# A change to a kernel

A Trainium2 kernel in raw Bass. Each change is traced through the code before it is run; then its result is given, and at the end why.

## The inputs

From the reference program:

~~~python
kernel_name = 'mk_flamingo_gated_d1_seqx_r4_4a5adc'
~~~

The reference program's inputs, by name, type and shape:

~~~text
x: float32 [32, 128, 1024]
ctx_4096: float32 [32, 128, 1024]
g_xattn: float32 [1]
g_ffn: float32 [1]
L0_xattn_Wq: float32 [1024, 1024]
L0_xattn_bq: float32 [1024]
L0_xattn_Wk: float32 [1024, 256]
L0_xattn_bk: float32 [256]
L0_xattn_Wv: float32 [1024, 256]
L0_xattn_bv: float32 [256]
L0_xattn_Wo: float32 [1024, 1024]
L0_xattn_bo: float32 [1024]
L0_ffn_weight: float32 [1024, 1024]
L0_ffn_bias: float32 [1024]
L0_ffn_lora_A: float32 [3, 16, 1024]
L0_ffn_lora_B: float32 [3, 1024, 16]
L0_ffn_lora_start_indices: int32 [4]
~~~

## The kernel

This version passes the check below. Parts that the changes do not touch are left out, as marked.

~~~python
from contextlib import ExitStack
import concourse.bass as bass
from concourse import mybir
F32 = mybir.dt.float32
F32R = mybir.dt.float32r
I32 = mybir.dt.int32
ALU = mybir.AluOpType
ACT = mybir.ActivationFunctionType
AX_X = mybir.AxisListType.X
P = 128
BATCHES = 32
EMBED = 1024
KC = EMBED // P
NUM_KV = 8
GROUPS = 4
DH = 32
KVD = NUM_KV * DH
HALF = EMBED // 2
UNITS = 8
SCALE = float(DH) ** -0.5
EPS = 1e-5
ADAPTERS = 3
RANK = 16
LR = ADAPTERS * RANK
LO_ROW = 64
STACK = LO_ROW + LR
DMA = 16
TERMS = 3
GROUP_MM = KC * TERMS
class Batch:
    def __init__(self, offset, pair=0):
        self.n = pair * 2 + offset if not isinstance(pair, int) else 2 * pair + offset
        self.par = offset % 2
        self.earlier = pair + offset // 2
        self.pair, self.offset = pair, offset
    def __add__(self, k):
        return Batch(self.offset + k, self.pair)
    def exists(self):
        return not isinstance(self.n, int) or 0 <= self.n < BATCHES
    def at(self, n):
        return isinstance(self.n, int) and self.n == n
def need(engine, semaphore, count):
    if not isinstance(count, int) or count > 0:
        engine.wait_ge(semaphore, count)
def unit_of(a, s):
    return (a, s) if s >= 0 else (a + (-1), s + UNITS)
def flat(t):
    return t.rearrange("p a b -> p (a b)") if len(t.shape) == 3 else t.rearrange("p a b c -> p (a b c)")
class Shared:
    def __init__(self, nc, ctx, x, at_dram):
        def sb(name, shape, dt=F32):
            return ctx.enter_context(nc.sbuf_tensor(name, shape, dt))
        def sem(name):
            return ctx.enter_context(nc.semaphore(name))
# ... lines 55 to 71 left out
        self.bank = [ctx.enter_context(nc.psum_tensor(f"bank{i}", [P, HALF], F32)) for i in range(8)]
        self.o_ps = self.bank[0:2]
        self.at_stored = [sem(f"at_stored{i}") for i in range(2)]
# ... lines 75 to 82 left out
    def wo_stage(self, w):
        return (self.raw_c + self.raw_x)[w % 4]
    def wo_part(self, w, t):
        k = 2 * (w % 4)
        return self.wos[w // 4][t][:, k:k + 2, :]
    def load_at(self, sp, b):
        need(sp, self.at_lo, b.n - 1)
        need(sp, self.at_stored[b.par], (b.earlier + 1) * DMA)
        sp.dma_start(self.raw_c[b.par][:, :], self.at_dram[b.n]).then_inc(self.at_loaded[b.par], DMA)
    def load_x_in(self, sp, b):
        need(sp, self.x1_ready, b.n * 2 - 2)
        sp.dma_start(self.raw_x[b.par][:, :], self.x[b.n]).then_inc(self.x_in_loaded[b.par], DMA)
    def high_at(self, act, b):
        need(act, self.at_loaded[b.par], (b.earlier + 1) * DMA)
        need(act, self.o_done, b.n * 2 - 2)
        self.nc.scalar.activation(flat(self.atT[b.par][0][:, :, :]), self.raw_c[b.par][:, :],
                                  ACT.Copy).then_inc(self.at_hi, 1)
    def low_at(self, engine, ops, b):
        need(engine, self.at_hi, b.n + 1)
        hi, lo = (flat(t[:, :, :]) for t in self.atT[b.par])
        ops.tensor_tensor(lo, self.raw_c[b.par][:, :], hi, ALU.subtract).then_inc(self.at_lo, 1)
    def bias_x(self, pool, b):
        need(pool, self.x_in_loaded[b.par], (b.earlier + 1) * DMA)
        t = self.raw_x[b.par][:, :]
        self.nc.gpsimd.tensor_tensor(t, t, self.bo_row[:, :], ALU.add).then_inc(self.x_biased, 1)
    def out_matmul(self, b, g, r):
        k, term = divmod(r, TERMS)
        return self.nc.tensor.matmul(self.o_ps[g][:, :], self.atT[b.par][term // 2][:, k, :],
                                     self.wos[g][term % 2][:, k, :], start=(r == 0), stop=(r == GROUP_MM - 1))
def attention_phase(nc, shared, x, x_t, ctx_in, g_xattn, g_ffn, wq, bq, wk, bk, wv, bv, wo, bo, starts, at_dram):
    with ExitStack() as ctx:
        def sb(name, shape, dt=F32):
            return ctx.enter_context(nc.sbuf_tensor(name, shape, dt))
        def sem(name):
            return ctx.enter_context(nc.semaphore(name))
# ... lines 118 to 123 left out
        moments_dram = nc.dram_tensor("moments", (BATCHES, P, 2), F32).ap()
# ... lines 125 to 161 left out
        at_stored = shared.at_stored
# ... lines 163 to 180 left out
        PARTS = {"c": 2, "x": 2, "q": 4, "k": 2}
        def count(kind, b, part):
            return b.n * PARTS[kind] + part + 1
        def context_slots(a, lows):
            return (0, 2) if a.at(-2) else (4, 5) if lows else (1, 4)
        X_SLOTS = (6, 7)
        CENTRE_SLOT, SCALE_SLOT = 0, 4
        def centre_slot(a):
            return SCALE_SLOT if a.at(-2) else 3 if a.at(-1) or a.at(0) else CENTRE_SLOT
        def stats_slot(a):
            return 6 if a.at(-2) else 5 if a.at(-1) else 2
        def raw_part(part):
            return slice(part * HALF, (part + 1) * HALF)
        def left_bank(kind, b, part):
            if kind == "q":
                return (qT_by_act, qT_by_dve)[part % 2], b.n * 2 + part // 2 + 1
            if kind == "p":
                return probsT_ready[part % 2], b.n * 4 + part // 2 + 1
            return (kD_by_act, kD_by_dve)[part], b.n + 1
        def fills(a):
            return [(None, None), (None, ("q", a, 2)), (None, ("q", a, 3)), (("k", a + 1, 0), None),
                    (None, ("k", a + 1, 1)), (None, ("q", a + 1, 0)),
                    (("q", a + 1, 1), None), (None, None)]
        def fill_in(a, s, late):
            if s < 0:
                a, s = a + (-1), s + UNITS
            f = fills(a)[s][late]
            return f if f is not None and f[1].exists() else None
        PLACES = [(s, step) for s in range(UNITS) for step in range(3) if step or s in (3, 6)]
        def turn_bank(s, step):
            return turn_ps[PLACES.index((s % UNITS, step)) % len(turn_ps)]
# ... lines 212 to 227 left out
        def group_of(a, m):
            i, r = divmod(m, GROUP_MM)
            return (a + 1, i + 1, r) if i < 2 else (a + 2, 0, r)
        def mm_bank(b, g):
            return mm_ps[(b.par + g) % 2]
        KV_STAGES = KC // 2
        STAGES = 3 * KV_STAGES
        SPLITS = {(-2, 0): [0], (-2, 1): [1], (-2, 2): [2], (-2, 3): [3], (-2, 5): [4], (-2, 6): [5],
# ... lines 236 to 238 left out
        def stage_count(w):
            return 2 * DMA + DMA * (w // 4)
        def stage_parts(w):
            k = 2 * (w % KV_STAGES)
            g = w // KV_STAGES
            hi, lo = (t[:, k:k + 2, :] if g == 0 else t[:, k:k + 2, (g - 1) * HALF:g * HALF]
                      for t in (wqs if g else wkv))
            return stage_tiles[w % 4].rearrange("p (k n) -> p k n", k=2), hi, lo
        def stages_in(a, s):
            return SPLITS.get((a.n, s), []) if isinstance(a.n, int) else []
        def twice(keys):
            return keys[:, :].rearrange("p (g d) -> p g d", d=DH).unsqueeze(2).broadcast_to(
                [P, NUM_KV, 2, DH])
        loop_pairs = 14
        before = [Batch(a) for a in (-2, -1, 0)]
        after = [Batch(a) for a in range(2 * loop_pairs + 1, BATCHES + 1)]
        def late_slot(a, s):
            return (a.n - 30) * UNITS + s if isinstance(a.n, int) and a.n >= 30 else None
        WO_HI, AT_HI, AT_LO, BIAS_X = (1, 2, 3, 4, 5, 6, 7, 8), (9, 11), (10, 12), (13, 14)
        BO_SLOT = BIAS_X[0] - 1
        OUT_MM, MM_PER_SLOT = 10, 6
        def split_in(a, s, behind):
            t = late_slot(a, s)
            return WO_HI.index(t - behind) if t is not None and t - behind in WO_HI else None
        def iterations(engine, body, first=before[1:]):
            for a in first:
                body(a)
            with engine.Fori(0, loop_pairs) as pair:
                body(Batch(1, pair))
                body(Batch(2, pair))
            for a in after:
                body(a)
        block = ctx.enter_context(nc.Block())
        @block.sync
        def _(sp):
# ... lines 274 to 277 left out
            def load_c(b):
                if b.exists():
                    need(sp, lo_ready["c"], (b + (-2)).n * 2 + 2)
                    sp.dma_start(c_raw[b.par][:, :], ctx_in[b.n]).then_inc(c_loaded[b.par], DMA)
            def load_xt(b):
                if b.exists():
                    need(sp, lo_ready["x"], (b + (-2)).n * 2 + 2)
                    sp.dma_start(xt_raw[b.par][:, :], x_t[b.n]).then_inc(xt_loaded[b.par], DMA)
            def load_x(b):
                if b.exists():
                    need(sp, stats_ready, b.n * 2)
                    sp.dma_start(x_nat[:, :], x[b.n]).then_inc(x_loaded, DMA)
            def store_moments(b):
                if b.exists():
                    need(sp, rstd_ready, b.n + 1)
                    sp.dma_start(moments_dram[b.n], mean_var[:, :]).then_inc(moments_stored, DMA)
            def spread_moments(b):
                if b.exists():
                    need(sp, moments_stored, (b.n + 1) * DMA)
                    sp.dma_start(moments[b.par][:, :, :],
                                 moments_dram[b.n].partition_broadcast(P)).then_inc(moments_loaded[b.par], DMA)
            def load_stage(w):
                if w >= 4:
                    sp.wait_ge(weight_lo, w - 3)
                tile = stage_tiles[w % 4]
                if w < KV_STAGES:
                    t = tile.rearrange("p (k n) -> p k n", k=2)
                    sp.dma_start(t[:, :, 0:KVD], wk_v[:, 2 * w:2 * w + 2, :]).then_inc(stage_loaded[w % 4], DMA)
                    sp.dma_start(t[:, :, KVD:], wv_v[:, 2 * w:2 * w + 2, :]).then_inc(stage_loaded[w % 4], DMA)
                else:
                    g, k = w // KV_STAGES - 1, 2 * (w % KV_STAGES)
                    sp.dma_start(tile.rearrange("p (k n) -> p k n", k=2),
                                 wq_v[:, k:k + 2, g * HALF:(g + 1) * HALF]).then_inc(stage_loaded[w % 4], DMA)
            def load_wo(w):
                k, cols = 2 * (w % 4), slice(w // 4 * HALF, (w // 4 + 1) * HALF)
                if w >= 4:
                    sp.wait_ge(shared.wo_lo, w - 3)
                sp.dma_start(shared.wo_stage(w)[:, :].rearrange("p (k n) -> p k n", k=2),
                             wo_v[:, k:k + 2, cols]).then_inc(shared.wo_loaded[w % 4], DMA)
# ... lines 317 to 342 left out
            def body(a):
                load_xt(a + 3)
                load_c(a + 3)
                load_x(a + 3)
                if a.at(30):
                    sp.wait_ge(lo_ready["c"], BATCHES * 2)
                    sp.wait_ge(lo_ready["x"], BATCHES * 2)
                    for w in range(4):
                        load_wo(w)
                if a.at(31):
                    sp.wait_ge(drained, 3 * BATCHES)
                    sp.dma_start(shared.bo_row[:, :], bo.partition_broadcast(P)).then_inc(bo_loaded, DMA)
                    for i in range(2):
                        sp.wait_ge(shared.wo_lo, 5 + i)
                        shared.load_at(sp, Batch(i))
                    for i in range(2):
                        sp.wait_ge(shared.wo_lo, 7 + i)
                        shared.load_x_in(sp, Batch(i))
                b = a + (-1)
                if b.exists():
                    need(sp, at_ready, b.n * 2 + 2)
                    sp.dma_start(at_dram[b.n], at_sb[b.par][:, :]).then_inc(at_stored[b.par], DMA)
                if a.at(30):
                    for w in range(4, KC):
                        load_wo(w)
                store_moments(a + 3)
                spread_moments(a + 3)
            iterations(sp, body)
        @block.tensor
        def _(pe):
            def bank_left(a, s, step):
                last = bank_before(a, s, step)
                if last is not None:
                    need(pe, *left_bank(*last))
# ... lines 377 to 394 left out
            def project(a, first, n):
                for m in range(first, first + n):
                    b, g, r = group_of(a, m)
                    if not b.exists():
                        continue
                    k, term = divmod(r, TERMS)
                    if r in (0, GROUP_MM // 2) and g < 2:
                        src = "x" if g else "c"
                        need(pe, lo_ready[src], count(src, b, int(r > 0)))
                    if r == 0:
                        need(pe, drained, b.n * 3 + g - 1)
                    if b.at(0) and r % (2 * TERMS) == 0:
                        pe.wait_ge(weight_lo, g * KV_STAGES + r // (2 * TERMS) + 1)
                    act_t = (xT if g else ctxT)[term // 2]
                    rhs = wqs[term % 2][:, k, (g - 1) * HALF:g * HALF] if g else wkv[term % 2][:, k, :]
# ... lines 410 to 430 left out
            def turn_probs(a, slot):
                b, s = unit_of(a, slot - 2)
                if not b.exists():
                    return
                need(pe, probs_ready, b.n * UNITS + s + 1)
                bank_left(a, slot, 1)
                for q in range(4):
                    mm = nc.tensor.transpose(turn_bank(slot, 1)[:, q * P:(q + 1) * P], probs[s % 4][:, q, :],
                                             ident[:, :])
                mm.then_inc(probs_turned, 1)
# ... lines 441 to 453 left out
            def first_out_projection(a, s):
# ... lines 455 to 458 left out
                for m in range(first, min(first + MM_PER_SLOT, 2 * GROUP_MM)):
# ... lines 460 to 462 left out
                    if m == 0:
                        pe.wait_ge(shared.at_lo, 1)
                        pe.wait_ge(drained, 3 * BATCHES)
                    mm = shared.out_matmul(Batch(0), g, r)
                    if r == GROUP_MM - 1:
                        mm.then_inc(shared.o_done, 1)
            def body(a):
                for s in range(UNITS):
                    scores(a, s)
                    if s % 2 == 0:
                        sum_values(*unit_of(a, s - 4))
                        sum_values(*unit_of(a, s - 3))
                    project(a, 9 * s, 5)
                    transposes(a, s, 0)
                    turn_probs(a, s)
                    project(a, 9 * s + 5, 4)
                    first_out_projection(a, s)
                    transposes(a, s, 1)
# ... lines 481 to 485 left out
        def _(act):
            def split_stage(w):
                src, hi, _ = stage_parts(w)
                act.wait_ge(stage_loaded[w % 4], stage_count(w))
                nc.scalar.activation(hi, src, ACT.Copy).then_inc(weight_hi, 1)
            def split_wo(w):
                act.wait_ge(shared.wo_loaded[w % 4], DMA * (w // 4 + 1))
                act.wait_ge(projected, 3 * BATCHES - 2 + w // 4)
                nc.scalar.activation(shared.wo_part(w, 0), shared.wo_stage(w)[:, :].rearrange("p (k n) -> p k n", k=2),
                                     ACT.Copy).then_inc(shared.wo_hi, 1)
            def take_turned(a, s, late):
# ... lines 497 to 499 left out
                kind, b, part = f
                if kind in "qk" and part % 2:
                    return
                need(act, turned[kind], count(*f))
                ps = turn_bank(s, 2 * late)
                if kind == "k":
                    if b.at(0):
                        act.wait_ge(kd_zeroed, 4)
                    need(act, scored, b.n * UNITS - UNITS)
# ... lines 509 to 514 left out
                elif kind == "q":
                    half = part // 2
                    need(act, scored, b.n * UNITS - UNITS + 4 * half + 2)
                    nc.scalar.activation(flat(qT[:, half, 0:4, :]), ps[:, :], ACT.Copy).then_inc(qT_by_act, 1)
            def x_highs(b, part):
                if not b.exists():
                    return
                need(act, xn_ready, b.n + 1)
                need(act, projected, b.n * 3)
                nc.scalar.activation(flat(xT[0][:, 4 * part:4 * part + 4, :]), xt_raw[b.par][:, raw_part(part)],
                                     ACT.Copy).then_inc(hi_ready["x"], 1)
            def context_highs(b, part):
                if not b.exists():
                    return
                need(act, c_loaded[b.par], (b.earlier + 1) * DMA)
                need(act, projected, b.n * 3 - 2)
                nc.scalar.activation(flat(ctxT[0][:, 4 * part:4 * part + 4, :]), c_raw[b.par][:, raw_part(part)],
                                     ACT.Copy).then_inc(hi_ready["c"], 1)
            def query_highs(b, half):
                if not b.exists():
                    return
                need(act, drained, b.n * 3 + half + 2)
                need(act, turned["q"], b.n * 4 - 2 + 2 * half)
                nc.scalar.activation(q_halves[:, half, :, 0, :],
                                     flat(q_sb[:, half:half + 1]).rearrange("p (q d) -> p q d", d=DH),
                                     ACT.Copy).then_inc(q_hi_ready, 1)
            def key_highs(b):
                if not b.exists():
                    return
                need(act, keys_drained, b.n + 1)
                need(act, turned["k"], b.n * 2)
                nc.scalar.activation(k_twice[0][:, :, :, :], twice(k_sb), ACT.Copy).then_inc(k_hi_ready, 1)
            def exponentials(b, s):
                if not b.exists():
                    return
                need(act, neg_max_ready, b.n * UNITS + s + 1)
                need(act, probs_turned, b.n * UNITS + s - 3)
                for q in range(4):
                    ins = nc.scalar.activation(probs[s % 4][:, q, :], score_ps[s % 2][:, q * P:(q + 1) * P],
                                               ACT.Exp, bias=neg_max[:, s, q:q + 1], scale=SCALE,
                                               accum_out=row_sum[:, s, q:q + 1])
                ins.then_inc(exp_done, 1)
            def copy_probsT(a, slot):
                b, s = unit_of(a, slot - 2)
                if not b.exists() or s % 2:
                    return
                need(act, probs_turned, b.n * UNITS + s + 1)
                need(act, values_summed, b.n * UNITS + s - 1)
                nc.scalar.activation(flat(probsT[0][:, :, :]), turn_bank(slot, 1)[:, :],
                                     ACT.Copy).then_inc(probsT_ready[0], 1)
            def body(a):
                for s in range(UNITS):
                    take_turned(a, s - 1, 1)
                    exponentials(a, s)
                    take_turned(a, s, 0)
                    copy_probsT(a, s)
                    if s in context_slots(a, False):
                        context_highs(a + 2, context_slots(a, False).index(s))
                    if s in X_SLOTS:
                        x_highs(a + 2, X_SLOTS.index(s))
                    if s == 1:
                        key_highs(a + 1)
                    if s == 4:
                        query_highs(a + 1, 0)
                    if s == 7:
                        query_highs(a + 1, 1)
                    for w in stages_in(a, s):
                        split_stage(w)
                    w = split_in(a, s, 0)
                    if w is not None:
                        split_wo(w)
                    if late_slot(a, s) in AT_HI:
                        act.wait_ge(projected, 3 * BATCHES)
                        shared.high_at(act, Batch(AT_HI.index(late_slot(a, s))))
            body(before[0])
# ... lines 590 to 594 left out
        def _(dve):
            def split_stage(w):
                src, hi, lo = stage_parts(w)
                dve.wait_ge(weight_hi, w + 1)
                nc.vector.tensor_tensor(lo, src, hi, ALU.subtract).then_inc(weight_lo, 1)
            def split_wo(w):
                dve.wait_ge(shared.wo_hi, w + 1)
                nc.vector.tensor_tensor(shared.wo_part(w, 1), shared.wo_stage(w)[:, :].rearrange("p (k n) -> p k n", k=2),
                                        shared.wo_part(w, 0), ALU.subtract).then_inc(shared.wo_lo, 1)
            def take_turned(a, s, late):
# ... lines 605 to 607 left out
                kind, b, part = f
                if kind in "qk" and part % 2 == 0:
                    return
                ps = turn_bank(s, 2 * late)
# ... lines 612 to 620 left out
                elif kind == "q":
                    half = part // 2
                    need(dve, turned["q"], count(*f))
                    need(dve, scored, b.n * UNITS - UNITS + 4 * half + 4)
                    nc.vector.tensor_copy(flat(qT[:, half, 4:8, :]), ps[:, :]).then_inc(qT_by_dve, 1)
            def x_lows(b, part):
                if not b.exists():
                    return
                need(dve, hi_ready["x"], count("x", b, part))
                hi, lo = (flat(t[:, 4 * part:4 * part + 4, :]) for t in xT)
                nc.vector.tensor_tensor(lo, xt_raw[b.par][:, raw_part(part)], hi,
                                        ALU.subtract).then_inc(lo_ready["x"], 1)
            def context_lows(b, part):
                if not b.exists():
                    return
                need(dve, hi_ready["c"], count("c", b, part))
                hi, lo = (flat(t[:, 4 * part:4 * part + 4, :]) for t in ctxT)
                nc.vector.tensor_tensor(lo, c_raw[b.par][:, raw_part(part)], hi,
                                        ALU.subtract).then_inc(lo_ready["c"], 1)
            def drain_keys(b):
                if not b.exists():
                    return
                need(dve, projected, b.n * 3 + 1)
                need(dve, k_lo_ready, b.n)
                nc.vector.tensor_tensor(k_sb[:, :], mm_bank(b, 0)[:, 0:KVD], bkv_row[:, 0:KVD],
                                        ALU.add).then_inc(keys_drained, 1)
            def drain(b, g):
# ... lines 648 to 654 left out
                else:
                    half = g - 1
                    if b.at(0):
                        dve.wait_ge(bq_loaded, DMA)
                    need(dve, q_lo_ready, b.n * 2 - 1 + half)
# ... lines 660 to 665 left out
            def maxima(b, s):
                if not b.exists():
                    return
                need(dve, scored, b.n * UNITS + s + 1)
                nc.vector.tensor_reduce(row_max[:, s, :], score_ps[s % 2][:, :].rearrange("p (q k) -> p q k", q=4),
                                        AX_X, ALU.max).then_inc(row_max_ready, 1)
                need(dve, row_max_ready, b.n * UNITS + s + 1)
                nc.vector.tensor_scalar(neg_max[:, s, :], row_max[:, s, :], -SCALE, None,
                                        ALU.mult).then_inc(neg_max_ready, 1)
            def inverse_sums(b, s):
                if not b.exists():
                    return
                need(dve, exp_done, b.n * UNITS + s + 1)
                nc.vector.reciprocal(inv_sum[:, s, :], row_sum[:, s, :]).then_inc(inv_ready, 1)
            def copy_probsT(a, slot):
                b, s = unit_of(a, slot - 2)
                if not b.exists() or s % 2 == 0:
                    return
                need(dve, probs_turned, b.n * UNITS + s + 1)
                need(dve, values_summed, b.n * UNITS + s - 1)
                nc.vector.tensor_copy(flat(probsT[1][:, :, :]), turn_bank(slot, 1)[:, :]).then_inc(probsT_ready[1], 1)
            def copy_at(b, s):
                half, j = divmod(s, GROUPS)
                if not b.exists() or j < GROUPS - 1:
                    return
                need(dve, values_summed, b.n * UNITS + s + 1)
                if half == 0:
                    need(dve, at_stored[b.par], b.earlier * DMA)
                nc.vector.tensor_copy(at_sb[b.par][:, half * HALF:(half + 1) * HALF],
                                      at_ps[:, :]).then_inc(at_ready, 1)
            def row_stats(b):
                if not b.exists():
                    return
                need(dve, x_loaded, (b.n + 1) * DMA)
                for h in range(2):
                    nc.vector.bn_stats(stats[:, h, :], x_nat[:, h * HALF:(h + 1) * HALF]).then_inc(stats_ready, 1)
            def variance(b):
                if not b.exists():
                    return
                nc.vector.bn_aggr(mean_var[:, :], flat(stats[:, :, :])).then_inc(mean_ready, 1)
                need(dve, mean_ready, b.n + 1)
                nc.vector.tensor_scalar(var_eps[:, :], mean_var[:, 1:2], EPS, None, ALU.add).then_inc(var_ready, 1)
            def before_variance(b):
                need(dve, stats_ready, b.n * 2 + 2)
                need(dve, moments_stored, b.n * DMA)
            def centre(b):
                if not b.exists():
                    return
                need(dve, xt_loaded[b.par], (b.earlier + 1) * DMA)
                need(dve, moments_loaded[b.par], (b.earlier + 1) * DMA)
                t = xt_raw[b.par][:, :].rearrange("p (k t) -> p k t", k=KC)
                mean = moments[b.par][:, :, 0].unsqueeze(1).broadcast_to([P, KC, P])
                nc.vector.tensor_tensor(t, t, mean, ALU.subtract).then_inc(x_centred, 1)
            def scale(b):
                if not b.exists():
                    return
                need(dve, x_centred, b.n + 1)
                t = xt_raw[b.par][:, :].rearrange("p (k t) -> p k t", k=KC)
                rstd = moments[b.par][:, :, 1].unsqueeze(1).broadcast_to([P, KC, P])
                nc.vector.tensor_tensor(t, t, rstd, ALU.mult).then_inc(xn_ready, 1)
            def body(a):
                for s in range(UNITS):
                    if s == stats_slot(a) + 1 and (a + 3).exists():
                        before_variance(a + 3)
                    maxima(a, s)
                    if s == 2:
                        drain(a + 1, 0)
                    take_turned(a, s - 1, 1)
                    inverse_sums(*unit_of(a, s - 1))
                    if s == stats_slot(a) + 1:
                        variance(a + 3)
                    copy_at(*unit_of(a, s - 3))
                    if s == 0:
                        drain_keys(a + 1)
                    if s == 6:
                        drain(a + 1, 2)
                    take_turned(a, s, 0)
                    copy_probsT(a, s)
                    if s == 3:
                        drain(a + 1, 1)
                    if s in context_slots(a, True):
                        context_lows(a + 2, context_slots(a, True).index(s))
                    if s == centre_slot(a):
                        centre(a + 2)
                    if s == SCALE_SLOT:
                        scale(a + 2)
                    if s in X_SLOTS:
                        x_lows(a + 2, X_SLOTS.index(s))
                    if s == stats_slot(a):
                        row_stats(a + 3)
                    for w in stages_in(a, s):
                        split_stage(w)
                    w = split_in(a, s, 1)
                    if w is not None:
                        split_wo(w)
                    if late_slot(a, s) == BO_SLOT:
                        dve.wait_ge(shared.gates_ready, 1)
                        dve.wait_ge(bo_loaded, DMA)
                        nc.vector.tensor_scalar(shared.bo_row[:, :], shared.bo_row[:, :], shared.tanhs[:, 0:1], None,
                                                ALU.mult).then_inc(shared.bo_scaled, 1)
                    if late_slot(a, s) in AT_LO:
                        shared.low_at(dve, nc.vector, Batch(AT_LO.index(late_slot(a, s))))
# ... lines 768 to 805 left out
        def _(pool):
            nc.gpsimd.iota(batch_i[:, :], pattern=[[1, BATCHES]], base=0, channel_multiplier=0).then_inc(batch_ready, 1)
            nc.gpsimd.iota(row_i[:, :], pattern=[[0, 1]], base=0, channel_multiplier=1).then_inc(batch_ready, 1)
            nc.gpsimd.memset(ident[:, :], 0.0).then_inc(ident_zeroed, 1)
# ... lines 810 to 816 left out
            def inverse_std(b):
                if not b.exists():
                    return
                need(pool, var_ready, b.n + 1)
                nc.gpsimd.tensor_tensor(mean_var[:, 1:2], var_eps[:, :], minus_half[:, :], ALU.pow).then_inc(rstd_ready, 1)
            def divide(b, s):
                if not b.exists():
                    return
                need(pool, inv_ready, b.n * UNITS + s + 1)
                nc.gpsimd.tensor_tensor(probs[s % 4][:, :, :], probs[s % 4][:, :, :],
                                        inv_sum[:, s, :].unsqueeze(2).broadcast_to([P, 4, P]),
                                        ALU.mult).then_inc(probs_ready, 1)
            def query_lows(b, half):
                if not b.exists():
                    return
                need(pool, q_hi_ready, b.n * 2 + half + 1)
                nc.gpsimd.tensor_tensor(q_halves[:, half, :, 1, :],
                                        flat(q_sb[:, half:half + 1]).rearrange("p (q d) -> p q d", d=DH),
                                        q_halves[:, half, :, 0, :], ALU.subtract).then_inc(q_lo_ready, 1)
            def key_lows(b):
                if not b.exists():
                    return
                need(pool, k_hi_ready, b.n + 1)
                nc.gpsimd.tensor_tensor(k_twice[1][:, :, :, :], twice(k_sb), k_twice[0][:, :, :, :],
                                        ALU.subtract).then_inc(k_lo_ready, 1)
            def body(a):
                for s in range(UNITS):
                    divide(*unit_of(a, s - 1))
                    if s == 2:
                        key_lows(a + 1)
                    if s == stats_slot(a) + 1:
                        inverse_std(a + 3)
                    if s == 4:
                        query_lows(a + 1, 0)
                    if s == 7:
                        query_lows(a + 1, 1)
                    t = late_slot(a, s)
                    if t in BIAS_X:
                        if t == BIAS_X[0]:
                            pool.wait_ge(shared.bo_scaled, 1)
                        shared.bias_x(pool, Batch(BIAS_X.index(t)))
# ... lines 858 to 860 left out
def ffn_phase(nc, shared, w_t, bias, lora_a_t, lora_b_t, out):
    with ExitStack() as ctx:
        def sb(name, shape, dt=F32):
            return ctx.enter_context(nc.sbuf_tensor(name, shape, dt))
        def sem(name):
            return ctx.enter_context(nc.semaphore(name))
        bank, o_ps = shared.bank, shared.o_ps
        f_ps, turn_ps, u_ps = bank[2:4], bank[4:6], bank[6:8]
        ident, minus_half, tanhs, x_in = shared.ident, shared.minus_half, shared.tanhs, shared.raw_x
        wf_right = [sb(f"wf_right_{t}", [P, KC, HALF], F32R) for t in ("hi", "lo")]
        wfs = [[t[:, :, HALF:EMBED] for t in shared.wide], [t[:, :, :] for t in wf_right]]
        lb_hi = sb("lb_hi", [STACK, EMBED], F32R)
        lb_lo = sb("lb_lo", [LR + 1, EMBED], F32R)
        la = sb("la", [P, KC, LR])
        x1 = [sb(f"x1_{i}", [P, EMBED]) for i in range(2)]
        x2T = [sb(f"x2T_{t}", [P, KC, P], F32R) for t in ("hi", "lo")]
        x2T_full = sb("x2T_full", [P, KC, P])
        out_sb = shared.result
        spare = sb("spare", [P, EMBED])
# ... lines 880 to 885 left out
        rstd = sb("rstd2", [P, 1])
        stage_loaded = [sem(f"wf_stage_loaded{i}") for i in range(4)]
        la_loaded = sem("la_loaded")
        lb_zeroed, lb_loaded, lb_hi_ready, lb_lo_ready = (sem(n) for n in ("lb_zeroed", "lb_loaded", "lb_hi_ready", "lb_lo_ready"))
        stack_set = sem("stack_set")
        weight_hi, weight_lo = sem("w_hi"), [sem("w_lo_by_dve"), sem("w_lo_by_pool")]
        o_done, x1_ready = shared.o_done, shared.x1_ready
        stats_ready, mean_ready, var_ready, rstd_ready, x2_ready = (
            sem(n) for n in ("stats_ready2", "mean_ready2", "var_ready2", "rstd_ready2", "x2_ready"))
        x2_turned, x2_hi, x2_full, x2_lo = sem("x2_turned"), sem("x2_hi"), sem("x2_full"), sem("x2_lo")
        u_done, u_odd_ready, u_ready, u_hi, u_lo = (
            sem(n) for n in ("u_done", "u_odd_ready", "u_ready", "u_hi", "u_lo"))
        f_done, out_ready = sem("f_done"), sem("out_ready")
        out_stored = [sem(f"out_stored{i}") for i in range(2)]
        stage_tiles = shared.raw_c + [out_sb[1], spare]
        lb_stage = flat(x2T_full[:, :, :])
        def stage(w):
            return stage_tiles[w % 4][:, :].rearrange("p (k n) -> p k n", k=2)
        def weight_part(w, t):
            k = 2 * (w % 4)
            return wfs[w // 4][t][:, k:k + 2, :]
        def wait_weight_lo(engine, w):
            engine.wait_ge(weight_lo[w % 2], w // 2 + 1)
        loop_pairs = 14
        after = [Batch(a) for a in range(2 * loop_pairs + 1, BATCHES)]
        def iterations(engine, body):
            body(Batch(0))
            with engine.Fori(0, loop_pairs) as pair:
                body(Batch(1, pair))
                body(Batch(2, pair))
            for i in after:
                body(i)
        block = ctx.enter_context(nc.Block())
        @block.sync
        def _(sp):
            w_v = w_t.rearrange("(k p) n -> p k n", p=P)
            def load_stage(w):
                k, cols = 2 * (w % 4), slice(w // 4 * HALF, (w // 4 + 1) * HALF)
                if w >= 4:
                    wait_weight_lo(sp, w - 4)
                sp.dma_start(stage(w), w_v[:, k:k + 2, cols]).then_inc(stage_loaded[w % 4], DMA)
            for w in range(2):
                load_stage(w)
            sp.dma_start(la[:, :, :], lora_a_t.rearrange("(k p) r -> p k r", p=P)).then_inc(la_loaded, DMA)
            for i in range(2):
                sp.wait_ge(shared.at_stored[i], DMA * (BATCHES // 2))
            sp.wait_ge(lb_zeroed, 1)
            sp.dma_start(lb_stage[0:LR, :], lora_b_t).then_inc(lb_loaded, DMA)
            sp.dma_start(lb_stage[LR:LR + 1, :], bias.unsqueeze(0)).then_inc(lb_loaded, DMA)
            sp.dma_start(lb_stage[LO_ROW:STACK, :], lora_b_t).then_inc(lb_loaded, DMA)
            for w in range(2, KC):
                load_stage(w)
            def body(i):
                if i.at(-1):
                    for w in (4, 5):
                        wait_weight_lo(sp, w)
                if (i + 3).exists():
                    shared.load_at(sp, i + 3)
                    shared.load_x_in(sp, i + 3)
                if i.exists():
                    need(sp, out_ready, i.n * 2 + 2)
                    sp.dma_start(out[i.n], out_sb[i.par][:, :]).then_inc(out_stored[i.par], DMA)
            body(Batch(-1))
            iterations(sp, body)
            for i in range(2):
                sp.wait_ge(out_stored[i], DMA * (BATCHES // 2))
        @block.tensor
        def _(pe):
            def out_projection(b, g):
                if not b.exists():
                    return
                need(pe, shared.at_lo, b.n + 1)
                need(pe, x1_ready, b.n * 2 + g - 1)
                for r in range(GROUP_MM):
                    mm = shared.out_matmul(b, g, r)
                mm.then_inc(o_done, 1)
            def feed_forward(b, g):
                if not b.exists():
                    return
                if b.at(0):
                    for w in (4 * g + 2, 4 * g + 3):
                        wait_weight_lo(pe, w)
                    pe.wait_ge(lb_lo_ready, 1)
                need(pe, x2_lo, b.n * 2 + 2)
                need(pe, out_ready, b.n * 2 + g - 1)
                for r in range(GROUP_MM):
                    k, term = divmod(r, TERMS)
                    nc.tensor.matmul(f_ps[g][:, :], x2T[term // 2][:, k, :], wfs[g][term % 2][:, k, :],
                                     start=(r == 0), stop=False)
                need(pe, u_lo, b.n + 1)
                cols = slice(g * HALF, (g + 1) * HALF)
                nc.tensor.matmul(f_ps[g][:, :], uT[:, :], lb_hi[:, cols], start=False, stop=False)
                nc.tensor.matmul(f_ps[g][:, :], uT[0:LR + 1, :], lb_lo[:, cols], start=False,
                                 stop=True).then_inc(f_done, 1)
            def turn_x2(b):
                if not b.exists():
                    return
                need(pe, x2_ready, b.n + 1)
                for f in range(2):
                    need(pe, x2_lo, b.n * 2 + f - 1)
                    need(pe, x2_full, b.n * 2 + f - 1)
                    for i in range(4):
                        k = 4 * f + i
                        mm = nc.tensor.transpose(turn_ps[f][:, i * P:(i + 1) * P],
                                                 out_sb[b.par][:, k * P:(k + 1) * P], ident[:, :])
                    mm.then_inc(x2_turned, 1)
            def lora_down(b):
                if not b.exists():
                    return
                if b.at(0):
                    pe.wait_ge(la_loaded, DMA)
                need(pe, x2_full, b.n * 2 + 2)
                need(pe, u_ready, b.n)
                for k in range(KC):
                    row = LO_ROW * (k % 2)
                    mm = nc.tensor.matmul(u_ps[k % 2][row:row + LR, 0:P], la[:, k, :], x2T_full[:, k, :],
                                          start=(k < 2), stop=(k >= KC - 2))
                mm.then_inc(u_done, 1)
            def body(i):
                if i.exists():
                    out_projection(i + 1, 1)
                lora_down(i)
                feed_forward(i, 0)
                feed_forward(i, 1)
                out_projection(i + 2, 0)
                turn_x2(i + 1)
            body(Batch(-1))
            iterations(pe, body)
        @block.scalar
        def _(act):
            def high_x2(b):
                if not b.exists():
                    return
                if b.at(0):
                    act.wait_ge(lb_lo_ready, 1)
                need(act, f_done, b.n * 2)
                need(act, u_done, b.n)
                for f in range(2):
                    need(act, x2_turned, b.n * 2 + f + 1)
                    part = slice(4 * f, 4 * f + 4)
                    nc.scalar.activation(x2T[0][:, part, :].rearrange("p k t -> p (k t)"), turn_ps[f][:, :],
                                         ACT.Copy).then_inc(x2_hi, 1)
                    nc.scalar.activation(x2T_full[:, part, :].rearrange("p k t -> p (k t)"), turn_ps[f][:, :],
                                         ACT.Copy).then_inc(x2_full, 1)
            def body(i):
                if (i + 2).exists():
                    shared.high_at(act, i + 2)
                high_x2(i + 1)
            def split_stage(w):
                act.wait_ge(stage_loaded[w % 4], DMA * (w // 4 + 1))
                nc.scalar.activation(weight_part(w, 0), stage(w), ACT.Copy).then_inc(weight_hi, 1)
            for w in range(4):
                split_stage(w)
            act.wait_ge(lb_loaded, 3 * DMA)
            nc.scalar.activation(lb_hi[:, :], lb_stage[0:STACK, :], ACT.Copy).then_inc(lb_hi_ready, 1)
            high_x2(Batch(0))
            for w in range(4, KC):
                split_stage(w)
            iterations(act, body)
        @block.vector
        def _(dve):
            def split_stage(w):
                dve.wait_ge(weight_hi, w + 1)
                nc.vector.tensor_tensor(weight_part(w, 1), stage(w), weight_part(w, 0),
                                        ALU.subtract).then_inc(weight_lo[0], 1)
            def attended(b, g):
                if not b.exists():
                    return
                cols = slice(g * HALF, (g + 1) * HALF)
                need(dve, o_done, b.n * 2 + g + 1)
                need(dve, shared.x_biased, b.n + 1)
                need(dve, out_ready, b.n * 2 - 2)
                nc.vector.scalar_tensor_tensor(out=x1[b.par][:, cols], in0=o_ps[g][:, :], scalar=tanhs[:, 0:1],
                                               in1=x_in[b.par][:, cols], op0=ALU.mult,
                                               op1=ALU.add).then_inc(x1_ready, 1)
            def norm(b):
                if not b.exists():
                    return
                for h in range(2):
                    need(dve, x1_ready, b.n * 2 + h + 1)
                    nc.vector.bn_stats(stats[:, h, :], x1[b.par][:, h * HALF:(h + 1) * HALF]).then_inc(stats_ready, 1)
                dve.wait_ge(shared.bo_scaled, 1)
                need(dve, stats_ready, b.n * 2 + 2)
                nc.vector.bn_aggr(mean_var[:, :], stats[:, :, :].rearrange("p h s -> p (h s)")).then_inc(mean_ready, 1)
                need(dve, mean_ready, b.n + 1)
                nc.vector.tensor_scalar(var_eps[:, :], mean_var[:, 1:2], EPS, None, ALU.add).then_inc(var_ready, 1)
                need(dve, rstd_ready, b.n + 1)
                need(dve, out_stored[b.par], b.earlier * DMA)
                nc.vector.tensor_scalar(out_sb[b.par][:, :], x1[b.par][:, :], mean_var[:, 0:1], rstd[:, 0:1],
                                        ALU.subtract, ALU.mult).then_inc(x2_ready, 1)
            def outputs(b, g):
                if not b.exists():
                    return
                cols = slice(g * HALF, (g + 1) * HALF)
                need(dve, f_done, b.n * 2 + g + 1)
                nc.vector.scalar_tensor_tensor(out=out_sb[b.par][:, cols], in0=f_ps[g][:, :], scalar=tanhs[:, 1:2],
                                               in1=x1[b.par][:, cols], op0=ALU.mult,
                                               op1=ALU.add).then_inc(out_ready, 1)
            def low_x2(b):
                if not b.exists():
                    return
                for f in range(2):
                    need(dve, x2_full, b.n * 2 + f + 1)
                    hi, lo = (t[:, 4 * f:4 * f + 4, :].rearrange("p k t -> p (k t)") for t in x2T)
                    nc.vector.tensor_tensor(lo, turn_ps[f][:, :], hi, ALU.subtract).then_inc(x2_lo, 1)
# ... lines 1091 to 1099 left out
                need(dve, u_ready, b.n + 1)
                need(dve, f_done, b.n * 2)
                nc.vector.tensor_copy(uT[0:LR, :], u_sb).then_inc(u_hi, 1)
                need(dve, u_hi, b.n + 1)
                nc.vector.tensor_tensor(uT[LO_ROW:STACK, :], u_sb, uT[0:LR, :], ALU.subtract).then_inc(u_lo, 1)
            def body(i):
                attended(i + 1, 1)
                split_u(i)
                norm(i + 1)
                outputs(i, 0)
                outputs(i, 1)
                attended(i + 2, 0)
                low_x2(i + 1)
            attended(Batch(0), 0)
            attended(Batch(0), 1)
            for i in range(2):
                dve.wait_ge(shared.at_stored[i], DMA * (BATCHES // 2))
            norm(Batch(0))
            nc.vector.tensor_scalar(uT[LO_ROW // 2:LO_ROW, :],
                                    shared.row_f[LO_ROW // 2:LO_ROW, 0:1].broadcast_to([LO_ROW // 2, P]), float(LR), None,
                                    ALU.is_equal).then_inc(stack_set, 1)
            for w in (0, 2):
                split_stage(w)
            dve.wait_ge(lb_hi_ready, 1)
            nc.vector.tensor_tensor(lb_lo[:, :], lb_stage[0:LR + 1, :], lb_hi[0:LR + 1, :],
                                    ALU.subtract).then_inc(lb_lo_ready, 1)
            attended(Batch(1), 0)
            low_x2(Batch(0))
            for w in (4, 6):
                split_stage(w)
            for w in (6, 7):
                wait_weight_lo(dve, w)
            iterations(dve, body)
        @block.gpsimd
        def _(pool):
            nc.gpsimd.memset(lb_stage, 0.0).then_inc(lb_zeroed, 1)
            def inverse_std(b):
                if not b.exists():
                    return
                need(pool, var_ready, b.n + 1)
                nc.gpsimd.tensor_tensor(rstd[:, :], var_eps[:, :], minus_half[:, :], ALU.pow).then_inc(rstd_ready, 1)
            def body(i):
                inverse_std(i + 1)
                if (i + 2).exists():
                    shared.low_at(pool, nc.gpsimd, i + 2)
                    shared.bias_x(pool, i + 2)
            def split_stage(w):
                pool.wait_ge(weight_hi, w + 1)
                nc.gpsimd.tensor_tensor(weight_part(w, 1), stage(w), weight_part(w, 0),
                                        ALU.subtract).then_inc(weight_lo[1], 1)
            inverse_std(Batch(0))
            for w in range(1, KC, 2):
                split_stage(w)
            iterations(pool, body)
def build_program(nc, x, x_t, ctx_in, g_xattn, g_ffn, wq, bq, wk, bk, wv, bv, wo, bo, w_t, bias, lora_a_t, lora_b_t,
                  starts, out):
    at_dram = nc.dram_tensor("attention_out", (BATCHES, P, EMBED), F32).ap()
    with ExitStack() as ctx:
        shared = Shared(nc, ctx, x, at_dram)
        attention_phase(nc, shared, x, x_t, ctx_in, g_xattn, g_ffn, wq, bq, wk, bk, wv, bv, wo, bo, starts, at_dram)
        ffn_phase(nc, shared, w_t, bias, lora_a_t, lora_b_t, out)
def kernel(x, ctx_4096, g_xattn, g_ffn, L0_xattn_Wq, L0_xattn_bq, L0_xattn_Wk, L0_xattn_bk, L0_xattn_Wv,
# ... lines 1162 to 1178 left out
    for name, a in (("ctx", ctx_4096), ("x_t", x)):
        ins[name] = np.asarray(a).reshape(BATCHES, P, KC, P).transpose(0, 3, 2, 1).reshape(BATCHES, P, EMBED)
    arrays, args = {}, []
    for name, a in ins.items():
        a = np.ascontiguousarray(a)
        arrays[f"in_{name}"] = a
        args.append(nc.dram_tensor(f"in_{name}", a.shape, mybir.dt.from_np(a.dtype), kind="ExternalInput").ap())
    args.append(nc.dram_tensor("out_x", (BATCHES, P, EMBED), F32, kind="ExternalOutput").ap())
# ... lines 1187 to 1190 left out
~~~

## The check

Each version is built for the chip and then run in the instruction-level simulator with its race detector on. The run must end, and the outputs must be finite and agree with the reference within bounds. A version can fail by a data race, a semaphore race, a deadlock, NaN or inf, wrong values, a read of memory that it has not written, or a refusal by the build. The simulator fills memory that was never written with NaN and refuses most reads of bytes that still belong to an earlier tile. The race detector takes semaphore waits and drains, with what follows from them, as order. Queue order serves between TensorE's matmuls and transposes, except in the row-tile case below; on another engine it does not order a compute instruction's write after an earlier compute instruction's read, whatever the distance. It also counts as data races, when nothing orders them, two engines on one PSUM bank and 32-partition quadrant, reads included; two matmuls from different row tiles of one tiling mode into one bank and quadrant; and two Pool instructions in which different Q7 cores both read or both write the same 16 partitions, the cores being counted from each operand's start partition. A wait on an engine's compute instruction covers its earlier compute instructions. Most reads of SBUF or PSUM bytes last written under another tensor's name are refused, padding included.

## Change 1, to the kernel above

~~~diff
--- before.py
+++ after.py
@@ -898,7 +898,7 @@
         f_done, out_ready = sem("f_done"), sem("out_ready")
         out_stored = [sem(f"out_stored{i}") for i in range(2)]
         stage_tiles = shared.raw_c + [out_sb[1], spare]
-        lb_stage = flat(x2T_full[:, :, :])
+        lb_stage = x1[1][:, :]
         def stage(w):
             return stage_tiles[w % 4][:, :].rearrange("p (k n) -> p k n", k=2)
         def weight_part(w, t):
@@ -924,16 +924,15 @@
                 if w >= 4:
                     wait_weight_lo(sp, w - 4)
                 sp.dma_start(stage(w), w_v[:, k:k + 2, cols]).then_inc(stage_loaded[w % 4], DMA)
-            for w in range(2):
+            for w in (0, 1, 3):
                 load_stage(w)
             sp.dma_start(la[:, :, :], lora_a_t.rearrange("(k p) r -> p k r", p=P)).then_inc(la_loaded, DMA)
-            for i in range(2):
-                sp.wait_ge(shared.at_stored[i], DMA * (BATCHES // 2))
             sp.wait_ge(lb_zeroed, 1)
             sp.dma_start(lb_stage[0:LR, :], lora_b_t).then_inc(lb_loaded, DMA)
             sp.dma_start(lb_stage[LR:LR + 1, :], bias.unsqueeze(0)).then_inc(lb_loaded, DMA)
             sp.dma_start(lb_stage[LO_ROW:STACK, :], lora_b_t).then_inc(lb_loaded, DMA)
-            for w in range(2, KC):
+            sp.wait_ge(shared.at_stored[1], DMA * (BATCHES // 2))
+            for w in (2, 4, 5, 6, 7):
                 load_stage(w)
             def body(i):
                 if i.at(-1):
@@ -962,16 +961,16 @@
             def feed_forward(b, g):
                 if not b.exists():
                     return
-                if b.at(0):
-                    for w in (4 * g + 2, 4 * g + 3):
-                        wait_weight_lo(pe, w)
-                    pe.wait_ge(lb_lo_ready, 1)
                 need(pe, x2_lo, b.n * 2 + 2)
                 need(pe, out_ready, b.n * 2 + g - 1)
                 for r in range(GROUP_MM):
                     k, term = divmod(r, TERMS)
+                    if b.at(0) and r % (2 * TERMS) == 0:
+                        wait_weight_lo(pe, g * KC // 2 + r // (2 * TERMS))
                     nc.tensor.matmul(f_ps[g][:, :], x2T[term // 2][:, k, :], wfs[g][term % 2][:, k, :],
                                      start=(r == 0), stop=False)
+                if b.at(0):
+                    pe.wait_ge(lb_lo_ready, 1)
                 need(pe, u_lo, b.n + 1)
                 cols = slice(g * HALF, (g + 1) * HALF)
                 nc.tensor.matmul(f_ps[g][:, :], uT[:, :], lb_hi[:, cols], start=False, stop=False)
@@ -1034,11 +1033,13 @@
             def split_stage(w):
                 act.wait_ge(stage_loaded[w % 4], DMA * (w // 4 + 1))
                 nc.scalar.activation(weight_part(w, 0), stage(w), ACT.Copy).then_inc(weight_hi, 1)
-            for w in range(4):
+            for w in range(2):
+                split_stage(w)
+            high_x2(Batch(0))
+            for w in range(2, 4):
                 split_stage(w)
             act.wait_ge(lb_loaded, 3 * DMA)
             nc.scalar.activation(lb_hi[:, :], lb_stage[0:STACK, :], ACT.Copy).then_inc(lb_hi_ready, 1)
-            high_x2(Batch(0))
             for w in range(4, KC):
                 split_stage(w)
             iterations(act, body)
@@ -1069,6 +1070,9 @@
                 nc.vector.bn_aggr(mean_var[:, :], stats[:, :, :].rearrange("p h s -> p (h s)")).then_inc(mean_ready, 1)
                 need(dve, mean_ready, b.n + 1)
                 nc.vector.tensor_scalar(var_eps[:, :], mean_var[:, 1:2], EPS, None, ALU.add).then_inc(var_ready, 1)
+                if b.at(0):
+                    for i in range(2):
+                        dve.wait_ge(shared.at_stored[i], DMA * (BATCHES // 2))
                 need(dve, rstd_ready, b.n + 1)
                 need(dve, out_stored[b.par], b.earlier * DMA)
                 nc.vector.tensor_scalar(out_sb[b.par][:, :], x1[b.par][:, :], mean_var[:, 0:1], rstd[:, 0:1],
@@ -1112,19 +1116,18 @@
                 low_x2(i + 1)
             attended(Batch(0), 0)
             attended(Batch(0), 1)
-            for i in range(2):
-                dve.wait_ge(shared.at_stored[i], DMA * (BATCHES // 2))
             norm(Batch(0))
             nc.vector.tensor_scalar(uT[LO_ROW // 2:LO_ROW, :],
                                     shared.row_f[LO_ROW // 2:LO_ROW, 0:1].broadcast_to([LO_ROW // 2, P]), float(LR), None,
                                     ALU.is_equal).then_inc(stack_set, 1)
-            for w in (0, 2):
-                split_stage(w)
+            split_stage(0)
+            low_x2(Batch(0))
+            split_stage(2)
             dve.wait_ge(lb_hi_ready, 1)
             nc.vector.tensor_tensor(lb_lo[:, :], lb_stage[0:LR + 1, :], lb_hi[0:LR + 1, :],
                                     ALU.subtract).then_inc(lb_lo_ready, 1)
+            dve.wait_ge(lb_lo_ready, 1)
             attended(Batch(1), 0)
-            low_x2(Batch(0))
             for w in (4, 6):
                 split_stage(w)
             for w in (6, 7):
~~~

### Trace

1. The hunks in order.
 - `lb_stage` becomes `x1[1][:, :]` instead of the flat `x2T_full`; both are [128, 1024] fp32.
 - SP: `load_stage(3)` (buffer `spare`) moves ahead. The two `at_stored` waits before the `lb_stage` loads go, and a wait on `at_stored[1]` now stands before stages 2, 4, 5, 6, 7.
 - PE `feed_forward`: weight waits move into the r loop for batch 0, and `lb_lo_ready` is waited on after the loop. Semaphores: `weight_lo[0..1]`, `lb_lo_ready`.
 - ACT prologue: the order becomes stages 0 and 1, `high_x2(Batch(0))`, stages 2 and 3, then `lb_hi`.
 - DVE `norm`: for batch 0 the `at_stored` waits sit before the rstd wait.
 - DVE prologue: `split_stage(0)`, `low_x2(Batch(0))`, `split_stage(2)`, `lb_lo`, a wait on `lb_lo_ready`, then `attended(Batch(1), 0)`.

2. `lb_stage` in `x1[1]`. Pool writes it with `memset(lb_stage, 0.0).then_inc(lb_zeroed, 1)`. SP waits `lb_zeroed >= 1` and then writes rows 0:48, 48 and 64:112. ACT waits `lb_loaded >= 48` and reads rows 0:112. DVE waits `lb_hi_ready` and reads rows 0:49. All bytes read were written, under the one name `x1_1`. Could `x1[1]` be overwritten too early? The first other writer is `attended(Batch(1), 0)`. It follows the DVE wait on `lb_hi_ready` (ACT's read) and the new `dve.wait_ge(lb_lo_ready, 1)` (DVE's own read). That new wait closes the question. The `attended(Batch(0), g)` calls write `x1[0]` only.

3. SP order. `load_stage(3)` writes `spare`. `load_stage(2)` writes `out_sb[1]`, which is `shared.result`, after `at_stored[1]` reaches 16 * 16 = 256. Batches 1, 3, ..., 31 give 16 stores of 16 each, so 256 is the full count. Stages 4 and 5 wait for the low halves of stages 0 and 1: `weight_lo[0] >= 1` and `weight_lo[1] >= 1`. Stage 6 waits `weight_lo[0] >= 2` and stage 7 waits `weight_lo[1] >= 2`. The line that defines `at_sb` is left out, so whether `spare` or `x1[1]` overlaps its bytes cannot be formed here.

4. DVE `norm(Batch(0))`. The `at_stored` waits precede the `tensor_scalar` into `out_sb[0]`. The earlier instructions write only `stats`, `mean_var` and `var_eps`. Nothing printed ties those to the stores, though the lines defining the statistics buffers are left out.

5. PE weight waits. For g = 0, r = 0, 6, 12, 18 wait on stages 0 to 3. For g = 1, `g * KC // 2` is 4, so stages 4 to 7. At r = 6 the chunk is k = 2, which is where stage 1 begins (k = 2 * (1 % 4)). The counts match the use. The `lb_lo_ready` wait still precedes the matmul that reads `lb_lo` and `lb_hi`.

6. ACT prologue, now run by hand. ACT does `split_stage(0)` after `stage_loaded[0] >= 16`, then `split_stage(1)`, so `weight_hi` = 2. It then calls `high_x2(Batch(0))`. What stands at the head of that function? The kernel reads `if b.at(0): act.wait_ge(lb_lo_ready, 1)`. No hunk touches these lines. The ACT hunk begins at `def split_stage(w)`, below `high_x2` and `body`. The hunk's line numbers agree: the net shift of -1 from the SP hunk is unchanged at the ACT hunk, since the PE hunk removes four lines and adds four. So `high_x2` keeps its wait.

7. Who raises `lb_lo_ready`? The only printed increment is DVE's `nc.vector.tensor_tensor(lb_lo[:, :], ...).then_inc(lb_lo_ready, 1)`, which sits after `dve.wait_ge(lb_hi_ready, 1)`. The only printed increment of `lb_hi_ready` is ACT's activation into `lb_hi`. After the change that activation comes behind `high_x2(Batch(0))`, `split_stage(2)` and `split_stage(3)` on the same engine. ACT is therefore parked on `lb_lo_ready >= 1` with the value 0, and the instruction that would lead to it is later in ACT's own stream. The Trainium skill's architecture page says that each engine has one instruction stream with its own program counter, and the PSUM page calls the ScalarE and VectorE queues strict FIFO. ACT cannot pass the wait to reach its `lb_hi` write.

8. Does DVE break the cycle another way? After `norm(Batch(0))` and `stack_set`, DVE runs `split_stage(0)` (`weight_hi >= 1`, met) and then `low_x2(Batch(0))`, which needs `x2_full >= 1`. `x2_full` is raised only inside `high_x2`, after ACT's blocked wait. So DVE stops even before `split_stage(2)` and the `lb_lo` subtract. That is a second closing of the same cycle.

9. In the passing order the wait was satisfiable: ACT wrote `lb_hi` before calling `high_x2(Batch(0))`, and DVE wrote `lb_lo` before `low_x2(Batch(0))`. The wait guarded the old staging bytes in `x2T_full`. With staging moved to `x1[1]` that hazard is gone, but the wait line is still executed.

10. The others while this stands. Pool does stage 1, then waits `weight_hi >= 4` for stage 3; `weight_hi` stays at 2. SP gets stages 4 and 5 issued, then waits `weight_lo[0] >= 2` for stage 6, which never comes. PE finishes `turn_x2(Batch(0))`; in `body(0)`, `lora_down` waits `x2_full >= 2`. All are stuck behind ACT. The left-out lines of `split_u` come later on DVE and cannot run before the stop.

11. Weighing. The possible overlap of `spare` or `x1[1]` with the attention output buffer rests on unseen lines and remains only a possibility. The cycle ACT (`lb_lo_ready`) to DVE (`x2_full`, `lb_hi_ready`) to ACT is certain on every schedule. The forecast is that the run never ends: a deadlock at the start of the feed-forward phase.

Verdict before the run: it deadlocks (chance of passing: 2 in 100).

### Result

The version deadlocked.

~~~text
DeadlockException: Deadlock detected!
simulate(): machine quiescent with 47 timeline(s) still parked — deadlock:
  core 0 I-3797: parked on SemWait { wait: SyncWait { sync_type: semaphore, id: 189, ant_name: Some("w_lo_by_dve"), wait_mode: sem_ge_imm, wait_value: Some(2), wait_reg: None }, receive_overhead_ns: 0 }
  core 0 I-3956: parked on SemWait { wait: SyncWait { sync_type: semaphore, id: 198, ant_name: Some("x2_full"), wait_mode: sem_ge_imm, wait_value: Some(2), wait_reg: None }, receive_overhead_ns: 29 }
  core 0 I-4689: parked on SemWait { wait: SyncWait { sync_type: semaphore, id: 186, ant_name: Some("lb_lo_ready"), wait_mode: sem_ge_imm, wait_value: Some(1), wait_reg: None }, receive_overhead_ns: 4 }
  core 0 I-4827: parked on SemWait { wait: SyncWait { sync_type: semaphore, id: 198, ant_name: Some("x2_full"), wait_mode: sem_ge_imm, wait_value: Some(1), wait_reg: None }, receive_overhead_ns: 7 }
[cut]
~~~

## Trying a fix

Steps 6 to 8 found it: `lb_lo_ready` 1 is ACT's wait, `x2_full` 1 is DVE's; by step 10, `w_lo_by_dve` 2 is SP's and `x2_full` 2 PE's. The message is cut. The repair must remove ACT's wait, obsolete once staging left `x2T_full`, keeping the new order.

~~~diff
--- before.py
+++ after.py
@@ -1016,6 +1016,4 @@
                 if not b.exists():
                     return
-                if b.at(0):
-                    act.wait_ge(lb_lo_ready, 1)
                 need(act, f_done, b.n * 2)
                 need(act, u_done, b.n)
~~~

ACT can now raise `x2_full` and go on to stages 2 and 3 and `lb_hi`, which releases DVE's `lb_lo`. `x2T_full` no longer holds staging bytes, and PE and `attended(Batch(1), 0)` keep their own waits on `lb_lo_ready`. The stage counts close without a cycle. The remaining risk is a race the deadlock hid: `spare`, `x1[1]` or the statistics may share bytes with attention stores still in flight, since the lines that define `at_sb` and the statistics buffers are left out. Chance of passing: 85 in 100.

The patched version passed the check.

The pass confirms that the wait in `high_x2` closed the cycle and that no second fault lay behind it in the check; the patched version was not run on a chip. The patch cures the fault: it gives up no overlap and no part of the change, and adds no order. PE and DVE still wait on `lb_lo_ready`. The run raises no objection to the early writes into `spare` and `x1[1]`.

## Why change 1 failed

A wait can be met only if the instruction that raises its count does not depend on one queued behind that wait; the Trainium skill states that ScalarE and VectorE queues are strict FIFO. Before the change ACT wrote `lb_hi` ahead of the call, so the wait was met and kept the rows staged in `x2T_full` from being overwritten. A chip would likely hang too, since the skill's debugging page names unsatisfiable semaphore waits as a cause of hangs; not run.

The trace in hindsight. Steps 6 to 8 decided it, and they hold. The printed part of the message bears out step 10 for SP and PE; no line for Pool is printed.

Steps 3 and 11 left open whether `spare` or `x1[1]` overlaps the attention output buffer. Those lines are left out. The patched version keeps both early writes and passes the check, so the simulator raises no objection there; for the chip that settles nothing. Step 4's statistics buffers rest on left-out lines in the same way.

To carry over. When a change moves a call earlier on one engine, list the waits inside the called function, including first-batch ones outside the diff, and trace each to its increment. If that increment depends on an instruction now later in the same engine's stream, the engines deadlock.
